# Two-layer transformer with softmax attention, low-rank FFN, routed experts, latent attention

A Trainium2 kernel in raw Bass, and a series of changes to it. Each change is traced through the code, then its result is given.

`first_layer` runs the first attention layer and a feed-forward chain with low-rank experts as one schedule of points `(i, p)`, where `4 * i + p // 8` is a group of four heads and `i` advances by batch. The tensor engine computes a first score product whose row maxima the vector engine reduces. The scalar engine negates the maxima, gpsimd splits them into three bf16 parts, and the sync engine's DMAs place those parts in rows 96 to 98 of `QS`, against rows of ones in `KS`, so that a second product yields scores with the maximum already subtracted. `V` holds 32 columns per head, 16 values followed by a one that yields the softmax denominator, and `xn` is also used under the name `fxn` for the feed-forward rows. Ordering is by explicit semaphores, raised by the producing instruction or DMA, or by a `sem_inc` behind a wait for it, and awaited by count.

## The inputs

The reference program's inputs, by name, type and shape:

~~~text
L0_attn_x: float32 [4, 512, 256]
L0_attn_Wq: float32 [256, 256]
L0_attn_bq: float32 [256]
L0_attn_Bq: float32 [16, 256]
L0_attn_Aq: float32 [256, 16]
L0_attn_Wk: float32 [256, 256]
L0_attn_bk: float32 [256]
L0_attn_Bk: float32 [16, 256]
L0_attn_Ak: float32 [256, 16]
L0_attn_Wv: float32 [256, 256]
L0_attn_bv: float32 [256]
L0_attn_Bv: float32 [16, 256]
L0_attn_Av: float32 [256, 16]
L0_attn_Wo: float32 [256, 256]
L0_attn_bo: float32 [256]
L0_attn_Bo: float32 [16, 256]
L0_attn_Ao: float32 [256, 16]
L0_ffn_W_base: float32 [256, 256]
L0_ffn_b_base: float32 [256]
L0_ffn_W_router: float32 [8, 256]
L0_ffn_A_w: float32 [8, 8, 256]
L0_ffn_B_w: float32 [8, 256, 8]
L1_attn_wq_down: float32 [256, 96]
L1_attn_q_norm_w: float32 [96]
L1_attn_wq_up: float32 [96, 2048]
L1_attn_wq_rope: float32 [96, 1024]
L1_attn_wkv_down: float32 [256, 64]
L1_attn_kv_norm_w: float32 [64]
L1_attn_wkv_up: float32 [64, 4096]
L1_attn_wk_rope: float32 [256, 64]
L1_attn_wo: float32 [2048, 256]
L1_ffn_gate_weight: float32 [32, 128, 256]
L1_ffn_up_weight: float32 [32, 128, 256]
L1_ffn_down_weight: float32 [32, 256, 128]
L1_ffn_topk_idx: int32 [2048, 4]
L1_ffn_topk_weight: float32 [2048, 4]
~~~

## The kernel

This version passes the check below. Parts that the changes do not touch are left out, as marked.

~~~python
from contextlib import ExitStack
import numpy as np
import concourse.bass as bass
from concourse import mybir
F32 = mybir.dt.float32
BF16 = mybir.dt.bfloat16
I32 = mybir.dt.int32
U32 = mybir.dt.uint32
ALU = mybir.AluOpType
ACT = mybir.ActivationFunctionType
AX = mybir.AxisListType.X
ds = bass.ds
P = 128
B, L, D = 4, 512, 256
TILES = B * L // P
TPB = L // P
KD = D // P
class Link:
    def __init__(self, eng, sem, tick=None):
        self.eng, self.sem, self.base, self.n, self.tick = eng, sem, 0, 0, tick
    def body(self, base):
        self.base, self.n = base, 0
    def __call__(self, ins):
        self.n += 1
        ins.then_inc(self.sem, 1)
        self.eng.wait_ge(self.sem, self.base + self.n)
        if self.tick is not None:
            stand(self.eng, self.tick)
def stand(eng, tick):
    eng.sem_inc(tick, 1)
# ... lines 31 to 48 left out
            def _(sp):
                for s in sems:
                    sp.sem_clear(s)
    ctx.callback(clear)
def layernorm(dve, r, b, xn, xn_ready):
    normal_rows(dve, r.x, b, r.mv, r.rstd, b * TPB, xn, xn_ready)
# ... lines 55 to 59 left out
class Rows:
    def __init__(self, ctx, nc):
        def sb(n, cols):
            return ctx.enter_context(nc.sbuf_tensor(n, [P, cols], F32))
        self.x, self.stats, self.mv = sb("x", TILES * D), sb("x_stats", 6 * TILES), sb("x_mv", 2 * TILES)
        self.var, self.rstd, self.tmp = sb("x_var", TILES), sb("x_rstd", TILES), sb("x_tmp", TILES)
NE, TOPK, INTER = 32, 4, 128
NC = TILES * TOPK
NBLK = 96
assert NBLK >= B * L * TOPK // P + NE - 1
class Scales:
    def __init__(self, ctx, nc, tag, cols):
        def sb(n, w):
            return ctx.enter_context(nc.sbuf_tensor(f"{tag}_{n}", [P, w], F32))
        self.mv, self.var, self.rstd, self.tmp = sb("mv", 2 * cols), sb("var", cols), sb("rstd", cols), sb("tmp", cols)
def batch_scales(dve, link, r, b, sc):
    for j in range(TPB):
        t = b * TPB + j
        ins = dve.bn_aggr(sc.mv[:, 2 * j:2 * j + 2], r.stats[:, 6 * t:6 * t + 6])
    link(ins)
    var = sc.mv[:, :].rearrange("p (j c) -> p j c", c=2)[:, :, 1]
    link(dve.tensor_scalar(sc.var[:, :], var, 1e-5, None, ALU.add))
    inverse_root(dve, link, sc.var[:, :], sc.rstd[:, :], sc.tmp[:, :])
def normal_rows(dve, x, b, mv, rstd, first, out, ready):
    for j in range(TPB):
        t = b * TPB + j
        dve.tensor_scalar(out[:, j * D:(j + 1) * D], x[:, t * D:(t + 1) * D], mv[:, 2 * (first + j):2 * (first + j) + 1],
                          rstd[:, first + j:first + j + 1], ALU.subtract, ALU.mult).then_inc(ready, 1)
def split3(pool, step, src, rest, hi, mid, lo, done):
    step(pool.tensor_copy(hi, src))
    step(pool.tensor_tensor(rest, src, hi, ALU.subtract))
    step(pool.tensor_copy(mid, rest))
    pool.tensor_tensor(lo, rest, mid, ALU.subtract).then_inc(done, 1)
# ... lines 93 to 95 left out
H, HD, HPG = 16, 16, 4
GROUPS = B * H // HPG
def first_layer(nc, r, ident, ring, wt, wmain, wlora, iota8, bias_qk, bias_v, bias_o, part_dram, slot, rows_dram,
                rows_clear, placed, early, middle, late, experts_in):
    E, R = 8, 8
    NM = D + E + E * R
    Q_PART, K_PART = (0, 0, 1, 1, 0, 2), (0, 1, 0, 1, 2, 0)
    NT = len(Q_PART) * HD
    KC = NT + 3
    SLOT = H * L
    PTS = 32
    x = r.x
    MX, TO, NRM = (0, 8, 16, 24), (1, 9, 17, 25), (2, 10, 18, 26)
    F1, F2 = 7, 25
    QSC, QLN, QT, QK, QV = 0, 1, 2, 3, 7
    AT, OP, OA, OST, OSC = 19, 20, 21, 23, 24
    def ffn_at(i, p, step):
        for n, at, b in ((1, F1, i + 2), (2, F2, i - 1), (2, F2 - PTS, i - 2)):
            if p == at + step and 0 <= b < B:
                return n, b
        return None
# ... lines 117 to 150 left out
    with ExitStack() as ctx:
        def sb(n, shape, dt=F32):
            return ctx.enter_context(nc.sbuf_tensor(f"a0_{n}", shape, dt))
        def ps(n, cols=512):
            return ctx.enter_context(nc.psum_tensor(f"a0_{n}", [P, cols], F32))
        def sem(n):
            return ctx.enter_context(nc.semaphore(f"a0_{n}"))
        QS = ring[:, 0:SLOT].bitcast(BF16)
        KS = ring[:, SLOT:2 * SLOT].bitcast(BF16)
# ... lines 160 to 164 left out
        xn, xT, xd = sb("xn", [P, TPB * D]), sb("xT", [P, KD * L]), sb("xd", [P, TPB * D])
        qf, rest, part = sb("qf", [P, 2 * L]), sb("rest", [P, L]), sb("part", [P, 2 * 3 * L], BF16)
        V = sb("V", [P, 3 * TPB * H * 32])
        Pr = sb("P", [P, 2 * HPG * L])
# ... lines 169 to 171 left out
        sa, s2, sd = (Scales(ctx, nc, f"a0_s{n}", TPB) for n in ("a", "2", "d"))
        AOT, fxn = xT, xn
        psU, psS, psW = ([ps(f"ps{n}{i}") for i in range(2)] for n in "USW")
        psO, psT = ps("psO"), ps("psT")
        (dstep, pstep, ptick, u_ready, u_free, s_ready, exp_done, pv_done, o_copied, t_ready, t_free, w_ready) = (sem(n) for n in (
            "dstep", "pstep", "ptick", "u_ready", "u_free", "s_ready", "exp_done", "pv_done", "o_copied", "t_ready",
            "t_free", "w_ready"))
        w_free = [sem(f"w_free{i}") for i in range(2)]
        (fn_ready, main_read, h_copied, gap_ready, ex_ready, h_gated, an_ready, xd_ready, o_read, biased, qf_ready, part_ready,
         nm_ready, mpart_ready, ones_set, pads_in, terms_in, max_in, hid_ones) = (sem(n) for n in (
             "fn_ready", "main_read", "h_copied", "gap_ready", "ex_ready", "h_gated", "an_ready", "xd_ready", "o_read",
             "biased", "qf_ready", "part_ready", "nm_ready", "mpart_ready", "ones_set", "pads_in", "terms_in", "max_in", "hid_ones"))
        part_saved = [sem(f"part_saved{i}") for i in range(2)]
        block = ctx.enter_context(nc.Block())
        def turned(eng, key):
            eng.wait_ge(t_ready, t_index[key] + 1)
        def emptied(eng, key):
            eng.wait_ge(t_free, t_index[key] + 1)
        def produced(eng, key):
            eng.wait_ge(w_ready, w_index[key] + 1)
        def released(eng, key):
            eng.wait_ge(w_free[w_index[key] % 2], w_index[key] // 2 + 1)
# ... lines 194 to 197 left out
        def _(pe):
# ... lines 199 to 210 left out
            def side(i, p):
                for key in turn_units(i, p):
# ... lines 213 to 216 left out
                    elif kind == "x":
                        _, n, b, u = key
                        pe.wait_ge(fn_ready, TPB * chain(n, b) + 2 * u + 2)
                        turn(key, [(psT[:, (2 * j + k) * P:(2 * j + k + 1) * P],
                                    fxn[:, (2 * u + j) * D + k * P:(2 * u + j) * D + (k + 1) * P]) for j in range(2) for k in range(KD)])
                    elif kind == "h":
                        _, n, b = key
                        pe.wait_ge(h_gated, chain(n, b) + 1)
                        turn(key, [(psT[0:64, j * P:(j + 1) * P], hid[:, j * 64:(j + 1) * 64]) for j in range(TPB)])
                    elif kind == "q":
# ... lines 227 to 235 left out
                for key in main_units(i, p):
# ... lines 237 to 245 left out
                    elif kind == "l":
                        _, n, b, c = key
                        emptied(pe, ("h", n, b))
                        for j in range(2):
                            ins = pe.matmul(out[:, j * D:(j + 1) * D], hidT[:, (2 * c + j) * P:(2 * c + j + 1) * P],
                                            wlora[0:65, 0:D], start=True, stop=True)
                    elif kind == "qk":
                        _, b, c = key
                        emptied(pe, ("q", b, KD - 1))
                        for k in range(KD):
                            ins = pe.matmul(out[:, :], w(k, c // 2, (c % 2) * P, (c % 2 + 1) * P), xT[:, k * L:(k + 1) * L],
                                            start=(k == 0), stop=(k == KD - 1))
                    else:
                        _, b, u = key
                        emptied(pe, ("q" if kind == "v" else "ao", b, KD - 1))
                        for j in range(2):
                            for k in range(KD):
                                o = k * L + (2 * u + j) * P
                                ins = pe.matmul(out[:, j * D:(j + 1) * D], xT[:, o:o + P], w(k, 2 if kind == "v" else 3, 0, D),
                                                start=(k == 0), stop=(k == KD - 1))
                    ins.then_inc(w_ready, 1)
            def maximum(g, c, qt):
                n, h, o = 16 * g + 4 * c + qt, (g % 4) * HPG + c, (g // 4 % 2) * SLOT
                if g % 4 == 0 and c == 0 and qt == 0:
                    pe.wait_ge(terms_in, 16 * 12 * (g // 4 + 1))
                if n >= 2:
                    pe.wait_ge(u_free, n - 1)
                pe.matmul(psU[n % 2][:, :], QS[0:NT, o + h * L + qt * P:o + h * L + (qt + 1) * P],
                          KS[0:NT, o + h * L:o + (h + 1) * L], start=True, stop=True).then_inc(u_ready, 1)
            def score(g, kt, c):
                n, h, o = 16 * g + 4 * kt + c, (g % 4) * HPG + c, (g // 4 % 2) * SLOT
                if kt == 0 and c == 0:
                    pe.wait_ge(max_in, 48 * (g + 1))
                    if g == 0:
                        pe.wait_ge(pads_in, 32)
                if n >= 2:
                    pe.wait_ge(exp_done, n - 1)
                pe.matmul(psS[n % 2][:, :], KS[0:KC, o + h * L + kt * P:o + h * L + (kt + 1) * P],
                          QS[0:KC, o + h * L:o + (h + 1) * L], start=True, stop=True).then_inc(s_ready, 1)
            def values(st):
                g, kt = st // 4, st % 4
                if kt == 0:
                    if g >= 1:
                        pe.wait_ge(o_copied, g)
# ... lines 290 to 299 left out
                ins.then_inc(pv_done, 1)
            pe.wait_ge(hid_ones, 1)
            for i, p in points:
                g, kt = 4 * i + p // 8, p // 2 % 4
# ... lines 304 to 312 left out
        def _(act):
            def side(i, p):
                for key in turn_units(i, p):
                    kind = key[0]
                    if kind == "o":
                        continue
                    turned(act, key)
                    if kind == "mx":
                        if key[1] >= 1:
                            act.wait_ge(mpart_ready, key[1])
                        act.mul(nm[:, :], psT[0:16, 0:P], -1.0).then_inc(t_free, 1)
                        emptied(act, key)
                        act.sem_inc(nm_ready, 1)
                    elif kind == "x":
                        act.copy(fxT[:, key[3] * 2 * D:(key[3] + 1) * 2 * D], psT[:, :]).then_inc(t_free, 1)
                    elif kind == "h":
                        act.copy(hidT[0:64, :], psT[0:64, :]).then_inc(t_free, 1)
                    elif kind == "q":
                        act.copy(xT[:, key[2] * L:(key[2] + 1) * L], psT[:, :]).then_inc(t_free, 1)
                    else:
                        act.activation(AOT[:, key[2] * L:(key[2] + 1) * L], psT[:, :], ACT.Identity,
                                       bias=bias_v[:, key[2]:key[2] + 1], scale=1.0).then_inc(t_free, 1)
                for key in main_units(i, p):
                    kind = key[0]
                    if kind == "m":
                        _, n, b, j = key
                        act.wait_ge(main_read, TPB * chain(n, b) + j + 1)
                        act.copy(hid[:, j * 64:(j + 1) * 64], bank(key)[:, D + E:NM]).then_inc(free_of(key), 1)
                    elif kind == "qk":
                        _, b, c = key
                        produced(act, key)
                        if b == 0 and c == 0:
                            act.wait_ge(pads_in, 32)
                        if 4 * b + c >= 2:
                            act.wait_ge(part_ready, 4 * b + c - 1)
                        act.activation(qf[:, (c % 2) * L:(c % 2 + 1) * L], bank(key)[:, :], ACT.Identity,
                                       bias=bias_qk[:, c:c + 1], scale=HD ** -0.5 if c < 2 else 1.0).then_inc(free_of(key), 1)
                        released(act, key)
                        act.sem_inc(qf_ready, 1)
                    elif kind == "v":
                        _, b, u = key
                        produced(act, key)
                        if b >= 3:
                            act.wait_ge(pv_done, 16 * (b - 2))
                        o = ((b % 3) * TPB + 2 * u) * H * 32
                        act.copy(V[:, o:o + 2 * H * 32].rearrange("p (j c) -> p j c", c=32)[:, :, 0:HD],
                                 bank(key)[:, :].rearrange("p (j c) -> p j c", c=HD)).then_inc(free_of(key), 1)
                if ffn_at(i, p, 5):
                    k = chain(*ffn_at(i, p, 5))
                    act.wait_ge(gap_ready, k + 1)
                    act.activation(ex[:, :], gap[:, :], ACT.Exp).then_inc(ex_ready, 1)
            for i, p in points:
                g, kt = 4 * i + p // 8, p // 2 % 4
                for c in (2 * (p % 2), 2 * (p % 2) + 1):
                    if live(g - 2):
                        st = 4 * (g - 2) + kt
                        act.wait_ge(s_ready, 4 * st + c + 1)
                        if st >= 2 and c == 0:
                            act.wait_ge(pv_done, st - 1)
                        o = ((kt % 2) * 4 + c) * L
                        act.activation(Pr[:, o:o + L], psS[c % 2][:, :], ACT.Exp).then_inc(exp_done, 1)
                if p % 8 == 0 and live(g - 3):
                    act.wait_ge(pv_done, 4 * (g - 2))
                    if g - 3 >= 1:
                        turned(act, ("o", g - 4))
                    act.copy(Osb[:, :], psO[:, :]).then_inc(o_copied, 1)
                side(i, p)
        @block.vector
        def _(dve):
# ... lines 382 to 391 left out
            def gates(n, b):
# ... lines 393 to 409 left out
                hv = hid[:, :].rearrange("p (g r) -> p g r", r=R)
                dve.tensor_tensor(hv, hv, G[:, :].unsqueeze(2).to_broadcast([P, 32, R]), ALU.mult).then_inc(h_gated, 1)
            def normalise(g):
                turned(dve, ("o", g))
                o = psT[:, :].rearrange("p (t a c) -> p t a c", t=TPB, c=32)
                rc = rec[:, :].rearrange("p (t a) -> p t a", t=TPB)
                link(dve.reciprocal(rc, o[:, :, :, HD]))
                a = (g % 4) * HPG * HD
                ao = AO[:, :].rearrange("p (t f) -> p t f", t=TPB)[:, :, a:a + HPG * HD]
                dve.tensor_tensor(ao.rearrange("p t (a d) -> p t a d", d=HD), o[:, :, :, 0:HD],
                                  rc.unsqueeze(3).to_broadcast([P, TPB, HPG, HD]), ALU.mult).then_inc(t_free, 1)
            def add(key, b, u):
                produced(dve, key)
                xj = x[:, (b * TPB + 2 * u) * D:(b * TPB + 2 * u + 2) * D]
                return dve.tensor_tensor(xj, bank(key)[:, :], xj, ALU.add).then_inc(free_of(key), 1)
            def side(i, p):
                g = 4 * i + p // 8
                if p in NRM and live(g - 3):
                    normalise(g - 3)
                if ffn_at(i, p, 0):
                    n, b = ffn_at(i, p, 0)
                    if n == 1 and b >= 1:
                        turned(dve, ("q", b - 1, KD - 1))
                    elif n == 2:
                        turned(dve, (("x", 1, 3, 1), ("q", 3, KD - 1), ("x", 2, 1, 1), ("x", 2, 2, 1))[b])
                    if n == 1:
                        normal_rows(dve, x, b, r.mv, r.rstd, b * TPB, fxn, fn_ready)
                    else:
                        normal_rows(dve, x, b, s2.mv, s2.rstd, 0, fxn, fn_ready)
                for step, js in ((2, (0, 1)), (3, (2,)), (4, (3,))):
                    if ffn_at(i, p, step):
                        for j in js:
                            gate_row(*ffn_at(i, p, step), j)
                if ffn_at(i, p, 5):
                    n, b = ffn_at(i, p, 5)
                    dve.wait_ge(main_read, TPB * (chain(n, b) + 1))
                    link(dve.tensor_tensor(gap[:, :], v3(top[:, :], 8)[:, :, 1], v3(top[:, :], 8)[:, :, 0], ALU.subtract))
                    dve.sem_inc(gap_ready, 1)
# ... lines 448 to 454 left out
                if ffn_at(i, p, 10):
# ... lines 456 to 458 left out
                    link(row_stats(dve, r, b))
                if ffn_at(i, p, 11) and ffn_at(i, p, 11)[0] == 2:
                    batch_scales(dve, link, r, ffn_at(i, p, 11)[1], sd)
                if ffn_at(i, p, 12) and ffn_at(i, p, 12)[0] == 2:
                    b = ffn_at(i, p, 12)[1]
                    if b >= 1:
                        dve.wait_ge(placed[(b - 1) % 2], 16 * TPB * TOPK * ((b - 1) // 2 + 1))
                    normal_rows(dve, x, b, sd.mv, sd.rstd, 0, xd, xd_ready)
                b = i + 1
                if 0 <= b < B:
                    if p == QSC:
                        batch_scales(dve, link, r, b, sa)
                    if p == QLN:
                        turned(dve, ("x", 2, 0, 1) if b == B - 1 else ("x", 1, b, 1))
                        normal_rows(dve, x, b, sa.mv, sa.rstd, 0, xn, an_ready)
                b = i - 1
                if 0 <= b < B:
                    if p in (OA, OA + 1):
                        dve.wait_ge(biased, TPB * (b + 1))
                        add(("p", b, p - OA), b, p - OA)
                    if p == OST:
                        for u in range(2):
                            released(dve, ("p", b, u))
                        link(row_stats(dve, r, b))
                    if p == OSC:
                        batch_scales(dve, link, r, b, s2)
            dve.memset(hidT[64:65, :], 1.0).then_inc(hid_ones, 1)
            for i, p in points:
                g, kt = 4 * i + p // 8, p // 2 % 4
                for qt in (2 * (p % 2), 2 * (p % 2) + 1):
                    if live(g):
                        n = 16 * g + 4 * kt + qt
                        dve.wait_ge(u_ready, n + 1)
                        if g >= 2 and kt == 0 and qt == 0:
                            turned(dve, ("mx", g - 2))
                        dve.tensor_reduce(mx[g % 2][:, 4 * kt + qt:4 * kt + qt + 1], psU[n % 2][:, :], AX, ALU.max
                                          ).then_inc(u_free, 1)
                side(i, p)
        @block.gpsimd
        def _(pool):
            step = Link(pool, pstep, ptick)
            step(pool.memset(part[0:3, 0:L], 1.0))
            step(pool.memset(qf[:, 0:L], 0.0))
            pool.memset(qf[:, 0:L].rearrange("p (a c) -> p a c", c=32)[:, :, HD:HD + 1], 1.0).then_inc(ones_set, 1)
            pool.wait_ge(ones_set, 1)
            pool.wait_ge(pads_in, 32)
            def bias(b):
                pool.wait_ge(an_ready, TPB * (b + 1))
                for j in range(TPB):
                    xj = x[:, (b * TPB + j) * D:(b * TPB + j + 1) * D]
                    pool.tensor_tensor(xj, xj, bias_o, ALU.add).then_inc(biased, 1)
                pool.wait_ge(biased, TPB * (b + 1))
            def terms(b, c):
                n, o = 4 * b + c, (c % 2) * 3 * L
                pool.wait_ge(qf_ready, n + 1)
                if n >= 2:
                    pool.wait_ge(part_saved[n % 2], 16 * (n // 2))
                split3(pool, step, qf[:, (c % 2) * L:(c % 2 + 1) * L], rest[:, :], part[:, o:o + L],
                       part[:, o + L:o + 2 * L], part[:, o + 2 * L:o + 3 * L], part_ready)
                pool.wait_ge(part_ready, n + 1)
            def maxima(g):
                pool.wait_ge(nm_ready, g + 1)
                if g >= 1:
                    pool.wait_ge(max_in, 48 * g)
                split3(pool, step, nm[:, :], nrest[:, :], mpart[:, 0:P], mpart[:, P:2 * P], mpart[:, 2 * P:3 * P], mpart_ready)
                pool.wait_ge(mpart_ready, g + 1)
            def rows(b, lo, hi):
                if b == 0 and lo == 0:
                    pool.wait_ge(rows_clear[0], rows_clear[1])
                for n in range(lo, hi):
                    j = n // TOPK
                    pool.wait_ge(xd_ready, b * TPB + j + 1)
                    scatter(pool, b * TPB * TOPK + n, slot, rows_dram, xd[:, j * D:(j + 1) * D], placed[b % 2])
                pool.wait_ge(placed[b % 2], 16 * (b // 2 * TPB * TOPK + hi))
            for i in range(-2, B + 2):
                b = i + 1
                if live(4 * i - 1):
                    maxima(4 * i - 1)
                if 0 <= b < B:
                    bias(b)
                    for c in range(4):
                        terms(b, c)
                for q, lo, hi in ((0, 0, 4), (1, 4, 10), (2, 10, 16)):
                    if 0 <= i - 2 < B:
                        rows(i - 2, lo, hi)
                    if live(4 * i + q):
                        maxima(4 * i + q)
        @block.sync
        def _(sp):
            def maxima(g):
                sp.wait_ge(mpart_ready, g + 1)
                o = (g // 4 % 2) * SLOT + (g % 4) * HPG * L
                for t in range(3):
                    sp.dma_start(QS[NT + t:NT + t + 1, o:o + HPG * L], mpart[:, t * P:(t + 1) * P]).then_inc(max_in, 16)
            sp.wait_ge(ones_set, 1)
            n = KS.shape[1] // L
            sp.dma_start(KS[NT:KC, :].rearrange("p (n q) -> p n q", q=L),
                         part[0:3, 0:L].unsqueeze(1).to_broadcast([3, n, L])).then_inc(pads_in, 16)
            n = 3 * TPB * H * 32 // L
            sp.dma_start(V[:, :].rearrange("p (n q) -> p n q", q=L),
                         qf[:, 0:L].unsqueeze(1).to_broadcast([P, n, L])).then_inc(pads_in, 16)
            for dst, src in early:
                sp.dma_start(dst, src).then_inc(experts_in, 16)
            for i in range(-2, B + 2):
                b = i + 1
                if live(4 * i - 1):
                    maxima(4 * i - 1)
                if 0 <= b < B:
                    for c in range(4):
                        sp.wait_ge(part_ready, 4 * b + c + 1)
                        sp.dma_start(part_dram[b, c // 2, :, (c % 2) * P:(c % 2 + 1) * P, :].rearrange("t p q -> p t q"),
                                     part[:, (c % 2) * 3 * L:(c % 2 + 1) * 3 * L].rearrange("p (t q) -> p t q", t=3)
                                     ).then_inc(part_saved[c % 2], 16)
                if live(4 * i):
                    maxima(4 * i)
                if 0 <= b < B:
                    for c in range(2):
                        sp.wait_ge(part_saved[c], 16 * 2 * (b + 1))
                    if b >= 2:
                        sp.wait_ge(s_ready, 16 * 4 * (b - 1))
                    for dst, which, order in ((QS, 0, Q_PART), (KS, 1, K_PART)):
                        for t, c in enumerate(order):
                            sp.dma_start(dst[HD * t:HD * t + HD, (b % 2) * SLOT:(b % 2 + 1) * SLOT].rearrange(
                                "d (h q) -> d h q", h=H), part_dram[b, which, c, :, :].rearrange("(h d) q -> d h q", d=HD)
                                ).then_inc(terms_in, 16)
                for q in (1, 2):
                    if live(4 * i + q):
                        maxima(4 * i + q)
                if i == B - 1:
                    sp.wait_ge(s_ready, 16 * 4 * (B - 1))
                    for dst, src in middle:
                        sp.dma_start(dst, src).then_inc(experts_in, 16)
            sp.wait_ge(s_ready, 16 * 4 * B)
            for dst, src in late:
                sp.dma_start(dst, src).then_inc(experts_in, 16)
def start_stage(nc, r, weight, wlora, wt, lora, bias_qk, loads, idx, iota, upper, route_loads, slot, block_expert, zero, rows_dram, rows_clear):
    with ExitStack() as ctx:
        def sb(n, shape, dt=F32):
            return ctx.enter_context(nc.sbuf_tensor(f"rt_{n}", shape, dt))
        sems = []
        def sem(n):
            sems.append(ctx.enter_context(nc.semaphore(f"rt_{n}")))
            return sems[-1]
        W = NE * NC
# ... lines 603 to 608 left out
        psW = ctx.enter_context(nc.psum_tensor("rt_psW", [P, W], F32))
        psC = ctx.enter_context(nc.psum_tensor("rt_psC", [P, W], F32))
# ... lines 611 to 615 left out
        def _(sp):
            for dst, src in route_loads:
                sp.dma_start(dst, src).then_inc(route_in, 16)
            for dst, src in loads:
                sp.dma_start(dst, src).then_inc(loaded, 16)
            sp.wait_ge(zero_ready, 1)
            n = 12
            for c in range(NBLK // n):
                sp.dma_start(rows_dram[c * n * P:(c + 1) * n * P, :].rearrange("(p j) (u d) -> p (j u) d", p=P, u=2),
                             zero[:, :].unsqueeze(1).to_broadcast([P, 2 * n, D // 2])).then_inc(rows_clear, 16)
        @block.gpsimd
        def _(pool):
            pool.memset(zero[:, :], 0.0).then_inc(zero_ready, 1)
        @block.vector
        def _(dve):
# ... lines 631 to 637 left out
            dve.tensor_tensor(ec(hot), idxf[:, :].unsqueeze(1).to_broadcast([P, NE, NC]),
                              iota[:, 0:NE].unsqueeze(2).to_broadcast([P, NE, NC]), ALU.is_equal).then_inc(hot_ready, 1)
            dve.wait_ge(counted, 1)
            link(dve.tensor_tensor_scan(run[:, :], one[:, 0:1].to_broadcast([P, W]), psC[:, :], 0.0, ALU.mult, ALU.add))
# ... lines 642 to 677 left out
        def _(pe):
            pe.wait_ge(hot_ready, 1)
            for q in range(W // 512):
                c = slice(q * 512, (q + 1) * 512)
                pe.matmul(psC[:, c], oneb[:, :], hot[:, c], start=True, stop=True)
                ins = pe.matmul(psW[:, c], upb[:, :], hot[:, c], start=True, stop=True)
            ins.then_inc(counted, 1)
            pe.wait_ge(loaded, 16 * len(loads))
            pe.wait_ge(counts_read, 1)
            for n in range(4 * KD):
                k, c = n // 4, n % 4
                if n >= 4:
                    pe.wait_ge(kept, n - 3)
                pe.matmul(psC[:, c * 512:c * 512 + D], lora[0][:, c * D + k * P:c * D + (k + 1) * P],
                          lora[1][:, c * D:(c + 1) * D], start=True, stop=True).then_inc(absorbed, 1)
def moe_stage(nc, tag, r, ident, weights, weights_in, slot, half_weight, block_expert, rows_dram, placed,
              out_dram, latent):
    x = r.x
    GU, DW = weights[:, 0:NE * KD * 2 * INTER], weights[:, NE * KD * 2 * INTER:]
    GRP, NX, NP = 4, 2, 8
    NGRP = NBLK // GRP
    with ExitStack() as ctx:
        def sb(n, shape, dt=F32):
            return ctx.enter_context(nc.sbuf_tensor(f"{tag}_{n}", shape, dt))
        def ps(n):
            return [ctx.enter_context(nc.psum_tensor(f"{tag}_{n}{i}", [P, 512], F32)) for i in range(2)]
        def sem(n):
            return ctx.enter_context(nc.semaphore(f"{tag}_{n}"))
# ... lines 706 to 718 left out
        def _(sp):
            def load(g):
                if g >= NX:
                    sp.wait_ge(turned, GRP * (g - NX + 1))
                o = (g % NX) * GRP * D
                sp.dma_start(xg[:, o:o + GRP * D].rearrange("p (j d) -> p j d", d=D),
                             rows_dram[g * GRP * P:(g + 1) * GRP * P, :].rearrange("(j p) d -> p j d", p=P)
                             ).then_inc(block_in[g % NX], 16)
            def save(n):
                sp.wait_ge(y_copied, 2 * n + 2)
                o = (n % 4) * 2 * D
                sp.dma_start(out_dram[2 * n * P:(2 * n + 2) * P, :].rearrange("(j p) d -> p j d", p=P),
                             ys[:, o:o + 2 * D].rearrange("p (j d) -> p j d", d=D)).then_inc(saved[n % 4], 16)
            if latent is not None:
                for dst, src in latent.loads:
                    sp.dma_start(dst, src).then_inc(latent.loaded, 16)
            for h in range(2):
                sp.wait_ge(placed[h], 16 * TPB * TOPK * B // 2)
            for g in range(NX):
                load(g)
            for g in range(NGRP):
                if g + NX < NGRP:
                    load(g + NX)
                for n in range(GRP // 2 * g, GRP // 2 * (g + 1)):
                    save(n)
        @block.gpsimd
        def _(pool):
            for n in range(4):
                pool.wait_ge(saved[n], 16 * NBLK // 8)
            for c in range(NC):
                if c >= NP:
                    pool.wait_ge(added, c - NP + 1)
                j = c % NP
                pool.indirect_dma_start(out=pk[:, j * D:(j + 1) * D], out_offset=None, in_=out_dram,
                                        in_offset=bass.IndirectOffsetOnAxis(ap=slot[:, c:c + 1], axis=0)
                                        ).then_inc(picked[j], 16)
        @block.scalar
        def _(act):
            for b in range(NBLK + 3):
                if b < NBLK:
                    act.wait_ge(turned, b + 1)
                    if b >= 2:
                        act.wait_ge(gu_done, b - 1)
                    act.copy(xgT[:, (b % 2) * D:(b % 2 + 1) * D], psX[b % 2][:, 0:D]).then_inc(xT_ready, 1)
                m = b - 1
                if 0 <= m < NBLK:
                    act.wait_ge(gu_done, m + 1)
                    if m >= 2:
                        act.wait_ge(hm_ready, m - 1)
                    act.activation(sg[:, (m % 2) * P:(m % 2 + 1) * P], psG[m % 2][:, 0:P], ACT.Silu).then_inc(sg_ready, 1)
                m = b - 3
                if 0 <= m:
                    act.wait_ge(y_done, m + 1)
                    if m >= 8:
                        act.wait_ge(saved[m // 2 % 4], 16 * (m // 8))
                    act.copy(ys[:, (m % 8) * D:(m % 8 + 1) * D], psY[m % 2][:, 0:D]).then_inc(y_copied, 1)
            if latent is not None:
                la = latent
                for h in range(H1):
                    act.wait_ge(made, h + 1)
                    o = h * P + (DR if h % 2 == 0 else 0)
                    act.copy(la.qw[:, o:o + KVR], (psX + psG)[h % 4][0:QR, 0:KVR]).then_inc(kept, 1)
                for c in range(PAIRS):
                    act.wait_ge(made, H1 + c + 1)
                    act.copy(la.vo[:, c * D:(c + 1) * D], (psX + psG)[c % 4][:, 0:D]).then_inc(kept, 1)
                act.copy(la.identb[:, :], ident[:, :])
                act.copy(la.mask[:, :], la.maskf[:, :])
        @block.vector
        def _(dve):
            for b in range(NBLK + 1):
                if b < NBLK:
                    dve.wait_ge(sg_ready, b + 1)
                    if b >= 2:
                        dve.wait_ge(h_turned, b - 1)
                    dve.tensor_tensor(hm[:, (b % 2) * P:(b % 2 + 1) * P], psG[b % 2][:, P:2 * P],
                                      sg[:, (b % 2) * P:(b % 2 + 1) * P], ALU.mult).then_inc(hm_ready, 1)
                m = b - 1
                if 0 <= m:
                    dve.wait_ge(h_turned, m + 1)
                    if m >= 2:
                        dve.wait_ge(y_done, m - 1)
                    dve.tensor_copy(hT[:, (m % 2) * P:(m % 2 + 1) * P], psH[m % 2][:, 0:P]).then_inc(hT_ready, 1)
            for t in range(TILES):
                xt = x[:, t * D:(t + 1) * D]
                for c in range(t * TOPK, (t + 1) * TOPK):
                    j = c % NP
                    dve.wait_ge(picked[j], 16 * (c // NP + 1))
                    if c % TOPK:
                        dve.wait_ge(added, c)
                    dve.scalar_tensor_tensor(out=xt, in0=pk[:, j * D:(j + 1) * D], scalar=half_weight[:, c:c + 1],
                                             in1=xt, op0=ALU.mult, op1=ALU.add).then_inc(added, 1)
                dve.wait_ge(added, (t + 1) * TOPK)
                dve.bn_stats(r.stats[:, 6 * t:6 * t + 6], xt)
        @block.tensor
        def _(pe):
            pe.wait_ge(weights_in[0], weights_in[1])
            expert = {}
            for b in range(-1, NBLK + 2):
                m = b + 1
                if m < NBLK:
# ... lines 819 to 824 left out
                    for k in range(KD):
                        ins = pe.transpose(psX[m % 2][:, k * P:(k + 1) * P], xg[:, o + k * P:o + (k + 1) * P], ident[:, :])
                    ins.then_inc(turned, 1)
                if 0 <= b < NBLK:
                    expert[b] = pe.value_load(block_expert[0:1, b:b + 1], min_val=0, max_val=NE - 1)
# ... lines 830 to 869 left out
ND = QR + KVR + DR
PAIRS = H1 // 2
class Latent:
    def __init__(self, ctx, nc):
        def sb(n, shape, dt=F32):
            return ctx.enter_context(nc.sbuf_tensor(f"la_{n}", shape, dt))
# ... lines 876 to 881 left out
    def prepare(self, ctx, nc, a, loaded):
        raw = ctx.enter_context(nc.sbuf_tensor("la_raw", [P, H1 * (QR + 2 * KVR + D)], F32))
# ... lines 884 to 886 left out
def latent_stage(nc, r, ident, la, slot, rows_dram, placed):
    AT = {3: 0, 2: 512, 0: 896, 1: 1024}
    BANKS = ((3,), (2, 0), (1,))
    NBK = len(BANKS)
    BT = {0: 0, 1: 512, 3: 896, 2: 1024}
    NS = 1280
    U_X, U_D, U_Q, U_K = 0, 2, 6, 7
    U_P = 9
    NU = U_P + 3 * PAIRS
    x = r.x
    with ExitStack() as ctx:
        def sb(n, shape, dt=F32):
            return ctx.enter_context(nc.sbuf_tensor(f"a1_{n}", shape, dt))
        def sem(n):
            return ctx.enter_context(nc.semaphore(f"a1_{n}"))
# ... lines 902 to 911 left out
        psA = ctx.enter_context(nc.psum_tensor("a1_psA", [P, 1536], F32))
        psP = ctx.enter_context(nc.psum_tensor("a1_psP", [P, 1536], F32))
        psU = ctx.enter_context(nc.psum_tensor("a1_psU", [P, 512], F32))
        psO = ctx.enter_context(nc.psum_tensor("a1_psO", [P, 512], F32))
# ... lines 916 to 922 left out
        def _(pe):
# ... lines 924 to 926 left out
            for b in range(B):
# ... lines 928 to 947 left out
                for e in range(2):
# ... lines 949 to 952 left out
                    ins.then_inc(u_ready, 1)
                def queries(c, part):
                    unit(U_P + 3 * c + part)
                    w = la.qsw[:, c * P:(c + 1) * P] if part == 1 else la.qw[:, (2 * c + part // 2) * P:(2 * c + part // 2 + 1) * P]
# ... lines 957 to 968 left out
                def turn(h):
                    pe.wait_ge(pT_ready, 1 + b * H1 + h)
                    for k, ts in enumerate(BANKS):
                        pe.wait_ge(quotient, NBK * (b * H1 + h) + k + 1)
                        for qt in ts:
                            for kt in range(qt + 1):
                                ins = pe.transpose(psP[:, BT[kt] + (qt - kt) * P:BT[kt] + (qt - kt + 1) * P],
                                                   pr[h % 2][:, AT[qt] + kt * P:AT[qt] + (kt + 1) * P], ident[:, :])
                    ins.then_inc(turned, 1)
                def values(c):
                    pe.wait_ge(pT_ready, 1 + b * H1 + 2 * c + 2)
# ... lines 980 to 1010 left out
        def _(act):
            act.sem_inc(exp_done, NBK)
            act.sem_inc(o_copied, 1)
            act.sem_inc(pT_ready, 1)
            for b in range(B):
                for j in range(TPB):
                    act.wait_ge(u_free, 1 + b * NU + U_D + j + 1)
                    for c, (lo, w) in enumerate(((0, QR), (QR, KVR))):
                        act.activation(junk[:, 0:w], dn[:, j * ND + lo:j * ND + lo + w], ACT.Square,
                                       accum_out=ss[:, 2 * j + c:2 * j + c + 1]).then_inc(ss_ready, 1)
                        act.wait_ge(ss_ready, b * 8 + 2 * j + c + 1)
                for s in range(H1 + 2):
                    if s < H1:
                        act.wait_ge(turned, b * H1 + s + 1)
                        for k, ts in enumerate(BANKS):
                            act.wait_ge(nb_ready, NBK * (b * H1 + s) + k + 1)
                            for t in ts:
                                ins = act.activation(pr[s % 2][:, AT[t]:AT[t] + (t + 1) * P], psA[:, AT[t]:AT[t] + (t + 1) * P],
                                                     ACT.Exp, bias=nb[s % 2][:, t:t + 1], scale=1.0,
                                                     accum_out=sums[s % 2][:, t:t + 1])
                            ins.then_inc(exp_done, 1)
                    if s >= 3 and s % 2:
                        c = (s - 3) // 2
                        act.wait_ge(v_done, 1 + b * PAIRS + c + 1)
                        if c == 0:
                            act.wait_ge(out_done, b + 1)
                        act.copy(oT[:, c * L:(c + 1) * L], psO[:, :]).then_inc(o_copied, 1)
                    if 1 <= s <= H1:
                        h = s - 1
                        act.wait_ge(turned, 2 + b * H1 + h + 1)
                        act.wait_ge(v_done, 1 + b * PAIRS + h // 2)
                        act.copy(prT[h % 2][:, :], psP[:, 0:NS]).then_inc(pT_ready, 1)
        @block.gpsimd
        def _(pool):
# ... lines 1045 to 1051 left out
            NP = 6
# ... lines 1053 to 1080 left out
        def _(dve):
# ... lines 1082 to 1085 left out
            NL = 13 + H1 * NBK + 14
            for b in range(B):
# ... lines 1088 to 1111 left out
                for e in range(2):
                    ready(U_K + e)
                    dve.tensor_copy(kT[:, e * L:(e + 1) * L], psU[:, :]).then_inc(u_free, 1)
                def queries(c, part):
                    n = U_P + 3 * c + part
                    ready(n)
# ... lines 1118 to 1135 left out
                def maxima(s, k):
                    dve.wait_ge(a_done, NBK * (b * H1 + s) + k + 1)
                    for t in BANKS[k]:
                        ins = dve.tensor_reduce(nb[s % 2][:, t:t + 1], psA[:, AT[t]:AT[t] + (t + 1) * P], AX, ALU.max,
                                                negate=True)
                    ins.then_inc(nb_ready, 1)
# ... lines 1142 to 1216 left out
def ffn_layout(a):
    g = lambda n: np.asarray(a["L0_ffn_" + n])
    E, R = g("A_w").shape[0:2]
# ... lines 1220 to 1240 left out
def program(nc, a, out):
    part_dram = nc.dram_tensor("part_dram", (B, 2, 3, D, L), BF16, kind="Internal").ap()
    rows_dram = nc.dram_tensor("rows_dram", (NBLK * P, D), F32, kind="Internal").ap()
    outs_dram = nc.dram_tensor("outs_dram", (NBLK * P, D), F32, kind="Internal").ap()
    with ExitStack() as ctx:
        def sb(n, shape, dt=F32):
            return ctx.enter_context(nc.sbuf_tensor(n, shape, dt))
        def sem(n):
            return ctx.enter_context(nc.semaphore(n))
# ... lines 1250 to 1260 left out
        with ExitStack() as c:
            fs = lambda n, shape, dt=F32: c.enter_context(nc.sbuf_tensor(n, shape, dt))
# ... lines 1263 to 1266 left out
            s2 = lambda n, shape, dt=F32: c2.enter_context(nc.sbuf_tensor(n, shape, dt))
# ... lines 1268 to 1291 left out
            def _(sp):
                sp.dma_start(xv, r.x[:, :].rearrange("p (t d) -> p t d", d=D)).then_inc(written, 16)
                sp.wait_ge(written, 16)
def kernel(**inputs):
# ... lines 1296 to 1301 left out
    for name, v in host.items():
        v = np.ascontiguousarray(v)
        arrays[f"in_{name}"] = v
        views[name] = nc.dram_tensor(f"in_{name}", v.shape, mybir.dt.from_np(v.dtype), kind="ExternalInput").ap()
    out = nc.dram_tensor("out_0", (B, L, D), F32, kind="ExternalOutput").ap()
# ... lines 1307 to 1309 left out
~~~

## The check

Each version is built for the chip and then run in the instruction-level simulator with its race detector on. The run must end, and the outputs must be finite and agree with the reference within bounds. A version can fail by a data race (a PSUM bank conflict among them), a semaphore race, a deadlock, NaN or inf, wrong values, a read of memory that it has not written, or a refusal by the build. The simulator fills memory that was never written with NaN and refuses most reads of bytes that still belong to an earlier tile.

## Change 1, to the kernel above

~~~diff
--- before.py
+++ after.py
@@ -275,9 +275,9 @@
             def score(g, kt, c):
                 n, h, o = 16 * g + 4 * kt + c, (g % 4) * HPG + c, (g // 4 % 2) * SLOT
                 if kt == 0 and c == 0:
-                    pe.wait_ge(max_in, 48 * (g + 1))
+                    pe.wait_ge(max_in, 16 * (g + 1))
                     if g == 0:
-                        pe.wait_ge(pads_in, 32)
+                        pe.wait_ge(ones_set, 1)
                 if n >= 2:
                     pe.wait_ge(exp_done, n - 1)
                 pe.matmul(psS[n % 2][:, :], KS[0:KC, o + h * L + kt * P:o + h * L + (kt + 1) * P],
~~~

This change lowers the wait on max_in in score from 48 * (g + 1) to 16 * (g + 1), and for the first group replaces its wait on pads_in with one on ones_set. Two things are to be checked: whether all three mpart rows of group g are in QS before score reads them, and whether the ones in KS[NT:KC, :] have landed before the first score matmul.

In `maxima` the sync engine issues three DMAs per group, into rows `NT + t` of `QS` for t = 0, 1, 2. With `NT` = 96 and `KC` = 99 these are rows 96, 97 and 98. Each carries `.then_inc(max_in, 16)`, and no wait stands between them, so a group adds 48. `score` reads `QS[0:KC, ...]`, all three rows, and for g = 0 it now waits for 16.

The Trainium skill's page "DMA: Bandwidth & Descriptors" states that a DMA's 16 is the sum of increments from separate engines, with any remainder from the issuing sequencer, and that completion is not FIFO per issuing engine. A count of 16 can therefore come from any of the three DMAs, or from a mixture. The threshold names no row, and PE's `terms_in` wait covers only rows 0 to 95.

The ones are safe: `pool.wait_ge(pads_in, 32)` precedes every `split3`, and `max_in` rises only after `mpart_ready`. The wait on `max_in` is ambiguous, so the first score matmul can read maximum rows that have not landed.

Verdict: it fails with a semaphore race.

Result: the version failed with a semaphore race.

~~~text
SemaphoreRace: PE (I-545) waits for semaphore $148 a0_max_in >= 16, which can be met by SP (I-5623) (incremented it to 16) and also by SP (I-5625) (incremented it to 48): on hardware the wait may pass after either.
~~~

## Change 2, to the kernel above

~~~diff
--- before.py
+++ after.py
@@ -277,7 +277,7 @@
                 if kt == 0 and c == 0:
                     pe.wait_ge(max_in, 48 * (g + 1))
                     if g == 0:
-                        pe.wait_ge(pads_in, 32)
+                        pe.wait_ge(ones_set, 1)
                 if n >= 2:
                     pe.wait_ge(exp_done, n - 1)
                 pe.matmul(psS[n % 2][:, :], KS[0:KC, o + h * L + kt * P:o + h * L + (kt + 1) * P],
@@ -341,8 +341,6 @@
                     elif kind == "qk":
                         _, b, c = key
                         produced(act, key)
-                        if b == 0 and c == 0:
-                            act.wait_ge(pads_in, 32)
                         if 4 * b + c >= 2:
                             act.wait_ge(part_ready, 4 * b + c - 1)
                         act.activation(qf[:, (c % 2) * L:(c % 2 + 1) * L], bank(key)[:, :], ACT.Identity,
@@ -352,6 +350,8 @@
                     elif kind == "v":
                         _, b, u = key
                         produced(act, key)
+                        if b == 0 and u == 0:
+                            act.wait_ge(ones_set, 1)
                         if b >= 3:
                             act.wait_ge(pv_done, 16 * (b - 2))
                         o = ((b % 3) * TPB + 2 * u) * H * 32
@@ -497,11 +497,11 @@
         @block.gpsimd
         def _(pool):
             step = Link(pool, pstep, ptick)
-            step(pool.memset(part[0:3, 0:L], 1.0))
-            step(pool.memset(qf[:, 0:L], 0.0))
-            pool.memset(qf[:, 0:L].rearrange("p (a c) -> p a c", c=32)[:, :, HD:HD + 1], 1.0).then_inc(ones_set, 1)
+            step(pool.memset(V[:, :], 0.0))
+            vv = V[:, :].rearrange("p (a c) -> p a c", c=32)
+            step(pool.memset(KS[NT:KC, :], 1.0))
+            pool.memset(vv[:, :, HD:HD + 1], 1.0).then_inc(ones_set, 1)
             pool.wait_ge(ones_set, 1)
-            pool.wait_ge(pads_in, 32)
             def bias(b):
                 pool.wait_ge(an_ready, TPB * (b + 1))
                 for j in range(TPB):
@@ -550,13 +550,6 @@
                 o = (g // 4 % 2) * SLOT + (g % 4) * HPG * L
                 for t in range(3):
                     sp.dma_start(QS[NT + t:NT + t + 1, o:o + HPG * L], mpart[:, t * P:(t + 1) * P]).then_inc(max_in, 16)
-            sp.wait_ge(ones_set, 1)
-            n = KS.shape[1] // L
-            sp.dma_start(KS[NT:KC, :].rearrange("p (n q) -> p n q", q=L),
-                         part[0:3, 0:L].unsqueeze(1).to_broadcast([3, n, L])).then_inc(pads_in, 16)
-            n = 3 * TPB * H * 32 // L
-            sp.dma_start(V[:, :].rearrange("p (n q) -> p n q", q=L),
-                         qf[:, 0:L].unsqueeze(1).to_broadcast([P, n, L])).then_inc(pads_in, 16)
             for dst, src in early:
                 sp.dma_start(dst, src).then_inc(experts_in, 16)
             for i in range(-2, B + 2):
@@ -576,6 +569,8 @@
                         sp.wait_ge(part_saved[c], 16 * 2 * (b + 1))
                     if b >= 2:
                         sp.wait_ge(s_ready, 16 * 4 * (b - 1))
+                    elif b == 0:
+                        sp.wait_ge(ones_set, 1)
                     for dst, which, order in ((QS, 0, Q_PART), (KS, 1, K_PART)):
                         for t, c in enumerate(order):
                             sp.dma_start(dst[HD * t:HD * t + HD, (b % 2) * SLOT:(b % 2 + 1) * SLOT].rearrange(
~~~

This change fills V and KS[NT:KC, :] with gpsimd memsets instead of DMAs from qf and part, and replaces the waits on pads_in with waits on ones_set. Two things are to be checked: whether the V memsets are complete before the scalar engine's first copy into V, and whether the memset of KS[NT:KC, :] is ordered against every other access to those bytes.

Gpsimd issues `step(pool.memset(V[:, :], 0.0))`, then `step(pool.memset(KS[NT:KC, :], 1.0))`, then the memset of column `HD` with `.then_inc(ones_set, 1)`. `Link` raises `pstep` and waits for it after each of the first two, so `ones_set` = 1 means that all three are complete. The scalar engine's "v" branch waits for that count at b = 0, u = 0, before `act.copy(V[...`. The copies write columns 0 to 15 of each 32, so the one in column 16 survives. `qf` and `part` no longer serve as DMA sources for the pads, so the dropped `pads_in` waits guard nothing.

`KS[NT:KC, :]` is rows 96 to 98. The DMAs into `KS` write `HD * t:HD * t + HD` for t below 6, which is rows 0 to 95, and `maximum` reads `KS[0:NT, ...]`. `score` reads up to row 98, and its first call executes `pe.wait_ge(ones_set, 1)`; every later score follows it on PE. The `early` loads stood behind the pad DMAs with no wait between in the kernel that passes, so they share no byte with the pads. The `middle` and `late` loads wait for `s_ready` at 192 and 256, after that first score.

Verdict: it passes the check.

Result: the version passed the check.

## Change 3, on top of change 2

~~~diff
--- before.py
+++ after.py
@@ -178,9 +178,9 @@
             "t_free", "w_ready"))
         w_free = [sem(f"w_free{i}") for i in range(2)]
         (fn_ready, main_read, h_copied, gap_ready, ex_ready, h_gated, an_ready, xd_ready, o_read, biased, qf_ready, part_ready,
-         nm_ready, mpart_ready, ones_set, pads_in, terms_in, max_in, hid_ones) = (sem(n) for n in (
+         nm_ready, mpart_ready, ones_set, terms_in, max_in, hid_ones) = (sem(n) for n in (
              "fn_ready", "main_read", "h_copied", "gap_ready", "ex_ready", "h_gated", "an_ready", "xd_ready", "o_read",
-             "biased", "qf_ready", "part_ready", "nm_ready", "mpart_ready", "ones_set", "pads_in", "terms_in", "max_in", "hid_ones"))
+             "biased", "qf_ready", "part_ready", "nm_ready", "mpart_ready", "ones_set", "terms_in", "max_in", "hid_ones"))
         part_saved = [sem(f"part_saved{i}") for i in range(2)]
         block = ctx.enter_context(nc.Block())
         def turned(eng, key):
@@ -569,8 +569,6 @@
                         sp.wait_ge(part_saved[c], 16 * 2 * (b + 1))
                     if b >= 2:
                         sp.wait_ge(s_ready, 16 * 4 * (b - 1))
-                    elif b == 0:
-                        sp.wait_ge(ones_set, 1)
                     for dst, which, order in ((QS, 0, Q_PART), (KS, 1, K_PART)):
                         for t, c in enumerate(order):
                             sp.dma_start(dst[HD * t:HD * t + HD, (b % 2) * SLOT:(b % 2 + 1) * SLOT].rearrange(
~~~

This change deletes the semaphore pads_in and removes the sync engine's wait on ones_set before the first batch's DMAs into QS and KS. Two things are to be checked: whether those DMAs are ordered after the memset of KS[NT:KC, :] or touch none of its bytes, and whether no remaining wait or increment uses pads_in.

The DMAs in question write `dst[HD * t:HD * t + HD, ...]` with `HD` = 16 and t from 0 to 5, which is rows 0 to 95. The memset covers `KS[NT:KC, :]`, rows 96 to 98, and `QS` is other columns of `ring`, so they share no byte. An order exists as well. For b = 0 the sync engine first waits for `part_saved[c]` at 32. Those saves are issued after `part_ready`, and gpsimd raises `part_ready` in `terms`, behind `pool.wait_ge(ones_set, 1)`. The reader of rows 96 to 98, `score`, keeps its own `pe.wait_ge(ones_set, 1)`.

In the version it starts from, the score wait names `ones_set`, the scalar engine's wait stands in the "v" branch on `ones_set`, gpsimd's wait is `pool.wait_ge(ones_set, 1)`, and the two DMAs that incremented `pads_in` have given way to memsets. The diff drops the name from the targets and from the strings at the same position, 19 to 18 in each, so every remaining name still receives its own semaphore.

Verdict: it passes the check.

Result: the version passed the check.

## Change 4, to the kernel above

~~~diff
--- before.py
+++ after.py
@@ -519,7 +519,7 @@
             def maxima(g):
                 pool.wait_ge(nm_ready, g + 1)
                 if g >= 1:
-                    pool.wait_ge(max_in, 48 * g)
+                    pool.wait_ge(max_in, 16 * g)
                 split3(pool, step, nm[:, :], nrest[:, :], mpart[:, 0:P], mpart[:, P:2 * P], mpart[:, 2 * P:3 * P], mpart_ready)
                 pool.wait_ge(mpart_ready, g + 1)
             def rows(b, lo, hi):
~~~

This change lowers the wait on max_in in the gpsimd function maxima from 48 * g to 16 * g. Two things are to be checked: whether all three DMAs of group g - 1 have finished reading mpart before split3 writes it again, and whether nm_ready at g + 1 implies, through score's wait on max_in, that those DMAs have completed.

For group g - 1 the sync engine issues three DMAs that read `mpart`, each adding 16 to `max_in`, so groups 0 to g - 1 add 48 * g. At g = 1 a count of 16 could be reached with reads still outstanding, so this line alone does not protect `mpart`. The line before it is `pool.wait_ge(nm_ready, g + 1)`.

The scalar engine raises `nm_ready` in its "mx" branch. `MX = (0, 8, 16, 24)` puts these turns at first points of groups, and the maxima of g are reduced during all eight points of g, so the turn falls in group g + 1 or later. At that group's first point, before `side(i, p)`, the scalar loop waits for `s_ready` at 16 * (g - 1) + 1.

That count comes from `score(g - 1, 0, 0)`, which waited for `max_in` at 48 * g. The Trainium skill's page "TensorE: Matmul & The Clock Gate" calls ScalarE strict FIFO, and `emptied(act, key)` awaits the negation's completion. All three DMAs are therefore finished before `split3` writes `mpart`, and 16 * g is already exceeded.

Verdict: it passes the check.

Result: the version passed the check.

## Change 5, to the kernel above

~~~diff
--- before.py
+++ after.py
@@ -341,8 +341,6 @@
                     elif kind == "qk":
                         _, b, c = key
                         produced(act, key)
-                        if b == 0 and c == 0:
-                            act.wait_ge(pads_in, 32)
                         if 4 * b + c >= 2:
                             act.wait_ge(part_ready, 4 * b + c - 1)
                         act.activation(qf[:, (c % 2) * L:(c % 2 + 1) * L], bank(key)[:, :], ACT.Identity,
~~~

This change removes the scalar engine's wait on pads_in before its first activation into qf. Two things are to be checked: whether the memsets of qf[:, 0:L] and the DMA that reads it into V are complete before that activation overwrites it, and whether the DMA into V has landed before the scalar engine's first copy into V.

Gpsimd fills `qf[:, 0:L]` and raises `ones_set`. The sync engine then issues a DMA from `qf[:, 0:L]` into `V`: 3 * 4 * 16 * 32 = 6144 columns, so the same 512 are read 12 times. With the `KS` pad it brings `pads_in` to 32. The scalar engine's "qk" unit for b = 0, c = 0 writes `qf[:, 0:L]`, the same bytes.

Its remaining wait is `produced(act, key)`, PE's projection of `xT`. The `part_ready` wait starts at `4 * b + c >= 2`, so c = 0 has none. Gpsimd does wait for `pads_in`, but its `terms` need `qf_ready`, which this activation leads to, so their `part_ready` comes too late to order this activation. Nothing connects the DMA's completion to the write. The memsets are unordered against it too, but the DMA's read is the later access and conflicts directly.

The copies into `V` are covered: c = 2 waits for `part_ready` at 1, raised behind gpsimd's `pads_in` wait, and `QV` = 7 follows `QK` = 3. The activation can still replace `qf` during the DMA and put projections into the padding of `V`.

Verdict: it fails with a data race.

Result: the version failed with a data race.

~~~text
RaceCondition: Single-core race (core 0)
WRITE(a0_qf) without proper synchronization with prior op READ(a0_qf) that updates a0_pads_in to 32, but this WRITE only waited on a0_pads_in >= 0. The prior op is SDMA packets on HWDGE queue of SP (qSPDynamicHW) engines 0,1,2,3,4,5,6,7,8,9,10,11,12,13,14,15 (#24 on engine 0).
Prior Instruction I-5588 :  SP DMACopy out=[dt.float32@a0_V_set:[[6144, 128], [512, 12], [1, 512]]] in=[dt.float32@a0_qf_set:[[1024, 128], [0, 12], [1, 512]]] queue=qSPDynamicHW mode=Copy oob_is_err=True cce_op=AluOpType.bypass single_packet=False ant_dge_precooked=False  update:S[a0_pads_in]+=16
[cut]
~~~

## Change 6, on top of change 3

~~~diff
--- before.py
+++ after.py
@@ -428,10 +428,9 @@
                     normalise(g - 3)
                 if ffn_at(i, p, 0):
                     n, b = ffn_at(i, p, 0)
-                    if n == 1 and b >= 1:
-                        turned(dve, ("q", b - 1, KD - 1))
-                    elif n == 2:
-                        turned(dve, (("x", 1, 3, 1), ("q", 3, KD - 1), ("x", 2, 1, 1), ("x", 2, 2, 1))[b])
+                    k = chain(n, b)
+                    if k >= 1:
+                        turned(dve, ("x",) + ((1, k - 1) if k <= B else (2, k - 1 - B)) + (1,))
                     if n == 1:
                         normal_rows(dve, x, b, r.mv, r.rstd, b * TPB, fxn, fn_ready)
                     else:
@@ -469,7 +468,8 @@
                     if p == QSC:
                         batch_scales(dve, link, r, b, sa)
                     if p == QLN:
-                        turned(dve, ("x", 2, 0, 1) if b == B - 1 else ("x", 1, b, 1))
+                        if b >= 1:
+                            turned(dve, ("q", b - 1, KD - 1))
                         normal_rows(dve, x, b, sa.mv, sa.rstd, 0, xn, an_ready)
                 b = i - 1
                 if 0 <= b < B:
@@ -569,6 +569,8 @@
                         sp.wait_ge(part_saved[c], 16 * 2 * (b + 1))
                     if b >= 2:
                         sp.wait_ge(s_ready, 16 * 4 * (b - 1))
+                    elif b == 0:
+                        sp.wait_ge(ones_set, 1)
                     for dst, which, order in ((QS, 0, Q_PART), (KS, 1, K_PART)):
                         for t, c in enumerate(order):
                             sp.dma_start(dst[HD * t:HD * t + HD, (b % 2) * SLOT:(b % 2 + 1) * SLOT].rearrange(
~~~

This change makes fxn writes wait on the previous chain's "x" transposes and xn writes on the previous batch's "q" transposes, and adds a first-batch wait on ones_set before the QS and KS DMAs. Two things are to be checked: whether each fxn write follows all pending "q" reads of the shared buffer, and whether each xn write follows all pending "x" reads of it.

`AOT, fxn = xT, xn` makes `fxn` and `xn` one buffer of four 256-column rows. At i = -1, p = `QLN` = 1, the vector engine writes batch 0's attention rows to `xn`, raising `an_ready`. At p = `F1` = 7 of the same i, `ffn_at` gives n = 1, b = 1, and `normal_rows` writes batch 1's rows to `fxn`, columns 0 to 1023 again.

In the version it starts from, the second write waits for `("q", 0, KD - 1)`, a turn that reads batch 0's rows. The new wait is for `("x", 1, 0, 1)`. PE runs that turn after `fn_ready` reaches 4, which the rows written at i = -2 supply, so it says nothing about the writes at p = 1. No wait between p = 1 and p = 7 covers even the completion of the earlier row write on the vector engine, and PE's pending "q" reads are uncovered as well.

The batch 0 `xn` write itself comes after the vector engine's `main_read` wait for chain (1, 0) at i = -2. The break is the `fxn` write, which can replace batch 0's attention rows before they are transposed.

Verdict: it fails with a data race.

Result: the version failed with a data race.

~~~text
RaceCondition: Single-core race (core 0)
WRITE(a0_xn) without proper synchronization with prior op WRITE(a0_xn) which is DVE instruction #130, but this WRITE is only synchronized with DVE instructions through #129.
Prior Instruction I-3434 : DVE TensorScalarPtr wait:S[a0_dstep]>=26 out=[dt.float32@a0_xn_set:[[1024, 128], [1, 256]]] in=[dt.float32@x_set:[[4096, 128], [1, 256]], dt.float32@a0_sa_mv_set:[[8, 128], [1, 1]], dt.float32@a0_sa_rstd_set:[[4, 128], [1, 1]]] op0=AluOpType.subtract reverse0=False op1=AluOpType.mult reverse1=False apply_transpose=False is_tensor_scalar_addr=False is_scalar_tensor_tensor=False is_tensor_tensor_scan=False negate_second_output=False  update:S[a0_an_ready]++1
[cut]
~~~
